# A change to a kernel

A Trainium2 kernel in raw Bass. Each change is traced through the code before it is run; then its result is given, and at the end why.

## The inputs

From the reference program:

~~~python
kernel_name = 'mk_xattn_ffn_d1_seqx_r8_f5f931'
~~~

The reference program's inputs, by name, type and shape:

~~~text
x: float32 [4, 512, 128]
ctx_1024: float32 [4, 77, 128]
L0_xattn_w_q: float32 [128, 128]
L0_xattn_b_q: float32 [128]
L0_xattn_w_kv: float32 [128, 256]
L0_xattn_b_kv: float32 [256]
L0_xattn_w_out: float32 [128, 128]
L0_xattn_b_out: float32 [128]
L0_ffn_gate_w: float32 [8, 128]
L0_ffn_gate_b: float32 [8]
L0_ffn_w1: float32 [8, 128, 176]
L0_ffn_b1: float32 [8, 176]
L0_ffn_w3: float32 [8, 128, 176]
L0_ffn_b3: float32 [8, 176]
L0_ffn_w2: float32 [8, 176, 128]
L0_ffn_b2: float32 [8, 128]
L0_ffn_sw1: float32 [128, 176]
L0_ffn_sb1: float32 [176]
L0_ffn_sw3: float32 [128, 176]
L0_ffn_sb3: float32 [176]
L0_ffn_sw2: float32 [176, 128]
L0_ffn_sb2: float32 [128]
~~~

## The kernel

This version passes the check below. Parts that the changes do not touch are left out, as marked.

~~~python
from contextlib import ExitStack
import concourse.bass as bass
from concourse import mybir
from concourse.alu_op_type import AluOpType as ALU
B, S, D, Z = 4, 512, 128, 77
HEADS, HD = 16, 8
E, HID = 8, 176
P = 128
NT = S // P
HZ = HEADS * Z
NZC = -(-HZ // P)
HZP = NZC * P
HALF = HZ // 2
QUART = HZ // 4
VC = HD + 1
VW_W = HEADS * VC
WIN_HEADS = 11
NFC = -(-(E + 1) * HID // P)
NEC = E * HID // P
FP = NFC * P
BANK = 512
EPS = 1e-5
MASK = 1e12
GW = 96
REP = 3 * Z
CHUNKS = list(range(NEC, NFC)) + list(range(NEC))
assert NEC * P == E * HID
C_ID, C_HM, C_TRI, C_ZM, C_LT = 0, P, P + HEADS, P + HEADS + Z, P + HEADS + Z + NZC * HEADS
C_END = C_LT + E * E
V_BQ, V_BK, V_BV, V_B1, V_B3 = 0, 1, 2, 3, 3 + NFC
V_BO = V_B3 + NFC
V_GB = V_BO + D
V_END = V_GB + E
def build(nc, x, ctx_t, ctx_rep, w_q, w_kv, w_out, gate_wt, w1, w3, w2, b2, vecs, consts, sel_rows, out):
    f32, f32r = mybir.dt.float32, mybir.dt.float32r
    ACT = mybir.ActivationFunctionType
    AX = mybir.AxisListType.X
    st = ExitStack()
    with st:
        def sb(name, cols, dt=f32):
            return st.enter_context(nc.sbuf_tensor(name, [P, cols], dt))
        def bank(name, n=1):
            return st.enter_context(nc.psum_tensor(name, [P, n * BANK], f32))
        def sem(name):
            return st.enter_context(nc.semaphore(name))
# ... lines 46 to 91 left out
        rwt = sb("rwt", S, f32r)
# ... lines 93 to 112 left out
        def tile_of(ap, t):
            return ap[:, t * P:(t + 1) * P]
        def turn_bank(f, g):
            return ps_t if f is not None else (ps_t, ps_u, ps_v)[g]
        def lg_banks(f, half):
            return ps_rby if f is None and half % 2 else ps_lg
        def group(g):
            return range(4 * g, min(4 * g + 4, NZC))
        def routed(n):
            return CHUNKS[n] < NEC
        NSH = NFC - NEC
        def h_slot(n):
            return n % 3 if n else 3
        SPLIT = list(range(3, 8))
        AIDED = [2, 8, 9, 10, 11]
        ALONE = [n for n in range(NFC) if routed(n) and n not in AIDED]
        def before(chunks, n):
            return sum(1 for i in chunks if i < n)
# ... lines 131 to 153 left out
        gate_ready, gchain, gexp_ready, gsub_ready = sem("gate_ready"), sem("gchain"), sem("gexp_ready"), sem("gsub_ready")
        rw_ready, rwt_ps_ready, rwt_ready = (sem(n) for n in ("rw_ready", "rwt_ps_ready", "rwt_ready"))
        u_ready, u_moved = sem("u_ready"), sem("u_moved")
        v_ready, p_ready = sem("v_ready"), sem("p_ready")
        t_ready, rb_ready, pr_ready, h_ready = sem("t_ready"), sem("rb_ready"), sem("pr_ready"), sem("h_ready")
# ... lines 159 to 162 left out
        N_KV_IN, N_ATTN_IN, N_FFN_IN, N_PADS = 3, 3, 10, 12
        def pipeline(engine, first, both, last):
            first()
            with engine.Fori(1, B) as a:
                both(a, a - 1)
            last(B - 1)
        def spread_keys(engine, kb, k, a):
            return engine.tensor_tensor(kb[:, :].rearrange("p (h z) -> p h z", h=HEADS),
                                        k[:, bass.ds(a * Z, Z)].bitcast(f32).unsqueeze(1).broadcast_to([P, HEADS, Z]),
                                        cst[:, C_HM:C_HM + HEADS].unsqueeze(2).broadcast_to([P, HEADS, Z]), ALU.mult)
# ... lines 173 to 196 left out
            def fetch(b):
                sp.wait_ge(vp_ready, 3 * b)
                sp.dma_start(rep_cur[:, :], ctx_rep[:, bass.ds(b * REP, REP)]).then_inc(rep_in, 16)
                sp.wait_ge(ln1_done, b * NT + NT)
                sp.wait_ge(xt_ps_ready, b)
                sp.dma_start(xn1[:, :], x_all[:, bass.ds(b * S, S)]).then_inc(xn1_in, 16)
            def store(b):
                sp.wait_ge(y_moved, b + 2)
                sp.dma_start(out[b, :, :], y_sb[:, :]).then_inc(out_done, 16)
# ... lines 206 to 221 left out
            def rstd_step(out_, in_):
                return pool.tensor_tensor(out_, in_, mhalf[:, 0:in_.shape[1]], ALU.pow)
            def rstd2_step(a):
                pool.wait_ge(ln2_eps, a + 1)
                rstd_step(rstd2[:, :], veps2[:, :]).then_inc(ln2_rstd, 1)
            def keys(a):
                pool.wait_ge(mx_ready, 2 * NT * a + 1)
                spread_keys(pool, kb_hi, k_hi, a).then_inc(kb_ready, 1)
                spread_keys(pool, kb_lo, k_lo, a).then_inc(kb_ready, 1)
            def values(a, g):
                c0, n = group(g)[0], len(group(g))
                pool.wait_ge(v_moved, 3 * a + g + 1)
                pool.tensor_tensor(vw4[:, c0:c0 + n, :, 0:HD],
                                   v_sb[:, c0 * P:(c0 + n) * P].rearrange("p (c h v) -> p c h v", c=n, v=HD),
                                   cst[:, C_ZM + c0 * HEADS:C_ZM + (c0 + n) * HEADS]
                                   .rearrange("p (c h) -> p c h", c=n).unsqueeze(3).broadcast_to([P, n, HEADS, HD]),
                                   ALU.mult).then_inc(vw_ready, 1)
            def weights():
                third = slice(64, 96)
                pool.wait_ge(w_his, 1)
                pool.wait_ge(ln1_rstd, 2)
                pool.tensor_tensor(b2_st[third, :], b2_sb[third, :], b2_st[third, :].bitcast(f32), ALU.subtract).then_inc(w_split, 1)
                pool.wait_ge(w_split, 1)
                for i, (lo, w, hi) in enumerate(((w1_lo, w1_sb, w1_hi), (w3_lo, w3_sb, w3_hi), (w2_lo, w2_sb, w2_hi))):
                    pool.wait_ge(w_his, 2 + i)
                    pool.tensor_tensor(lo[:, :], w[:, :], hi[:, :].bitcast(f32), ALU.subtract).then_inc(w_split, 1)
            def multiply(f, n):
                pool.wait_ge(p_ready, f * NFC + n + 3)
                pool.wait_ge(rb_moved, f * len(AIDED) + before(AIDED, n) + 2)
                pool.wait_ge(h_ready, f * NFC + n - 1)
                pool.tensor_tensor(pr_sb[n % 2][:, :], rb_sb[:, :], p_sb[n % 2][:, :], ALU.mult).then_inc(pr_aided, 1)
            def lower(f, n):
                k = f * NFC + n
                pool.wait_ge(h_hi_ready, f * len(SPLIT) + before(SPLIT, n) + 1)
                pool.wait_ge(down_done, k + 1)
                pool.tensor_tensor(h_lo[n % 3][:, :], h_sb[h_slot(n)][:, :], h_hi[n % 3][:, :].bitcast(f32),
                                   ALU.subtract).then_inc(h_lo_ready, 1)
# ... lines 259 to 277 left out
            def both(a, f):
                keys(a)
                for g in range(3):
                    values(a, g)
                multiply(f, 2)
                for n in SPLIT:
                    lower(f, n)
                multiply(f, 8)
                multiply(f, 9)
                rstd2_step(a)
                multiply(f, 10)
                multiply(f, 11)
            def last(f):
                for n in range(NFC):
                    if n in SPLIT:
                        lower(f, n)
                    if n in AIDED:
                        multiply(f, n)
            pipeline(pool, first, both, last)
        @block.scalar
        def _(act):
# ... lines 299 to 302 left out
            def weights(i):
                if i == 0:
                    act.wait_ge(ffn_in, 16 * N_FFN_IN)
                    act.wait_ge(pads, N_PADS)
                    act.activation(w2_sb[:, NEC * P:FP], w2_sb[:, NEC * P:FP], ACT.Copy, scale=0.5).then_inc(w2_half, 1)
                    act.activation(b2_st[:, :], b2_sb[:, :], ACT.Copy).then_inc(w_his, 1)
                if i == 2:
                    act.wait_ge(w2_half, 1)
                hi, w = ((w1_hi, w1_sb), (w3_hi, w3_sb), (w2_hi, w2_sb), (sel, sel_sb))[i]
                act.activation(hi[:, :], w[:, :], ACT.Copy).then_inc(w_his, 1)
            def normalise_2(a, tiles):
                act.wait_ge(ln2_shift, a)
                for t in tiles:
                    act.activation(tile_of(xn2, t), tile_of(x1, t), ACT.Identity,
                                   bias=nmr2[:, t:t + 1], scale=rstd2[:, t:t + 1]).then_inc(xn2_ready, 1)
            def move_xt(a):
                act.wait_ge(xt_ps_ready, a + 1)
                act.activation(xt[:, :], ps_t[:, :], ACT.Copy).then_inc(xt_ready, 1)
            def q_upper(a):
                act.wait_ge(q_ps_ready, a + 1)
                act.activation(q_hi[:, :], ps_m[:, :], ACT.Identity, bias=bq).then_inc(q_hi_ready, 1)
            def move_values(a, g):
                n = len(group(g)) * P
                act.wait_ge(vp_ready, 3 * a + g + 1)
                act.wait_ge(vw_ready, 3 * a + 1)
                act.activation(v_sb[:, g * BANK:g * BANK + n], (ps_m if g == 1 else ps_t)[:, 0:n], ACT.Copy).then_inc(v_moved, 1)
            def exps(a, half):
                t, g = divmod(half, 2)
                part = lg[t % 2][:, g * HALF:(g + 1) * HALF]
                act.wait_ge(lg_sub, a * 2 * NT + half + 2)
                act.activation(part, part, ACT.Exp).then_inc(exp_done, 1)
            def move_pt(a, t, g, f):
                cols = min(BANK, HZP - g * BANK)
                act.wait_ge(pt_ps_ready, a * 3 * NT + 3 * t + g + 1)
                if t >= 2 and g == 0:
                    act.wait_ge(av_ready, a * NT + t - 1)
                act.activation(pt[t % 2][:, g * BANK:g * BANK + cols], turn_bank(f, g)[:, 0:cols], ACT.Copy).then_inc(pt_moved, 1)
            def move_aot(a):
                act.wait_ge(aot_ps_ready, a + 1)
                act.activation(aot[:, :], ps_t[:, :], ACT.Identity, bias=bv).then_inc(aot_ready, 1)
            def move_x2(a):
                act.wait_ge(x2_ps_ready, a + 1)
                act.activation(x2t[:, :], ps_t[:, :], ACT.Copy).then_inc(x2_ready, 1)
            def x2_upper(f):
                act.wait_ge(x2_ps_ready, f + 1)
                act.wait_ge(v_ready, f * NFC + 1)
                act.activation(x2t_hi[:, :], ps_t[:, :], ACT.Copy).then_inc(x2_hi_ready, 1)
            def router_exp(f):
                act.wait_ge(gsub_ready, f + 1)
                act.activation(ge[:, :], ge[:, :], ACT.Exp).then_inc(gexp_ready, 1)
            def move_rwt(f):
                act.wait_ge(rwt_ps_ready, f + 1)
                act.activation(rwt[:, :], ps_t[:, :], ACT.Copy).then_inc(rwt_ready, 1)
            def u_step(f, n):
                k, c = f * NFC + n, CHUNKS[n]
                act.wait_ge(u_ready, k + 1)
                act.wait_ge(p_ready, k + 1)
                act.activation(u_sb[n % 2][:, :], ps_u[:, :], ACT.Identity, bias=vec[:, V_B1 + c:V_B1 + c + 1]) \
                    .then_inc(u_moved, 1)
            def move_rb(f, n):
                if n not in AIDED:
                    return
                e = f * NEC + n - NSH
                act.wait_ge(rb_ready, e + 1)
                act.wait_ge(pr_aided, f * len(AIDED) + before(AIDED, n) + 1)
                act.activation(rb_sb[:, :], ps_rb[:, :], ACT.Copy).then_inc(rb_moved, 1)
            def tanh_step(f, n):
                act.wait_ge(p_ready, f * NFC + n + 3)
                act.activation(t_sb[n % 2][:, :], p_sb[n % 2][:, :], ACT.Tanh, scale=0.5).then_inc(t_ready, 1)
            def upper(f, n):
                if n not in SPLIT:
                    return
                k = f * NFC + n
                act.wait_ge(h_ready, k + 1)
                act.wait_ge(down_done, k + 1)
                act.activation(h_hi[n % 3][:, :], h_sb[h_slot(n)][:, :], ACT.Copy).then_inc(h_hi_ready, 1)
            def move_y(f):
                act.wait_ge(down_done, f * NFC + NFC + 3)
                act.wait_ge(out_done, 16 * f + 16)
                act.activation(y_sb[:, :], ps_y[:, :], ACT.Copy).then_inc(y_moved, 1)
            def first():
                move_xt(0)
                q_upper(0)
                move_values(0, 0)
                move_values(0, 1)
                exps(0, 0)
                move_values(0, 2)
                exps(0, 1)
                for t in range(NT):
                    for g in range(3):
                        move_pt(0, t, g, None)
                    if t < NT - 1:
                        exps(0, 2 * t + 2)
                        exps(0, 2 * t + 3)
                    weights(t)
                move_aot(0)
                move_x2(0)
                x2_upper(0)
                router_exp(0)
                u_step(0, 0)
                tanh_step(0, 0)
            def both(a, f):
                move_xt(a)
                u_step(f, 1)
                q_upper(a)
                move_values(a, 0)
                tanh_step(f, 1)
                u_step(f, 2)
                move_values(a, 1)
                tanh_step(f, 2)
                u_step(f, 3)
                move_rwt(f)
                exps(a, 0)
                move_values(a, 2)
                move_rb(f, 2)
                tanh_step(f, 3)
                exps(a, 1)
                for t in range(NT):
                    n = 4 + t
                    u_step(f, n)
                    move_pt(a, t, 0, f)
                    move_pt(a, t, 1, f)
                    upper(f, n - 1)
                    if t < NT - 1:
                        exps(a, 2 * t + 2)
                    move_pt(a, t, 2, f)
                    tanh_step(f, n)
                    if t < NT - 1:
                        exps(a, 2 * t + 3)
                u_step(f, 8)
                upper(f, 7)
                move_aot(a)
                tanh_step(f, 8)
                for n in range(9, NFC):
                    u_step(f, n)
                    move_rb(f, n - 1)
                    if n == 11:
                        normalise_2(a, range(0, 2))
                    if n == 12:
                        move_x2(a)
                        x2_upper(a)
                    tanh_step(f, n)
                    if n == 11:
                        normalise_2(a, range(2, NT))
                router_exp(a)
                u_step(a, 0)
                tanh_step(a, 0)
                move_y(f)
            def last(f):
                for n in range(1, NFC):
                    u_step(f, n)
                    upper(f, n - 1)
                    if n > 3:
                        move_rb(f, n - 1)
                    tanh_step(f, n)
                    if n == 3:
                        move_rwt(f)
                        move_rb(f, 2)
                move_y(f)
            pipeline(act, first, both, last)
        @block.vector
        def _(dve):
            for s, credit in ((lg_sub, 1), (mx_ready, 1), (vw_ready, 1), (p_ready, 2), (pr_ready, 1), (down_done, 3), (rb_moved, 1), (pr_aided, 1)):
                dve.sem_inc(s, credit)
            def stats1_step(tiles):
                for t in tiles:
                    dve.bn_stats(stats1[:, 6 * t:6 * t + 6], tile_of(x_all, t)).then_inc(ln1_stats, 1)
            def ln1(tiles):
                for t in tiles:
                    dve.wait_ge(ln1_stats, t + 1)
                    dve.bn_aggr(mv1[:, 2 * t:2 * t + 2], stats1[:, 6 * t:6 * t + 6]).then_inc(ln1_mv, 1)
                t0, t1 = tiles[0], tiles[-1] + 1
                dve.wait_ge(ln1_mv, t1)
                dve.tensor_scalar(veps1[:, t0:t1], mv1[:, 2 * t0:2 * t1].rearrange("p (t s) -> p t s", s=2)[:, :, 1], EPS, None,
                                  ALU.add).then_inc(ln1_eps, 1)
            def normalise1(part, tiles):
                dve.wait_ge(ln1_rstd, part + 1)
                if part == 1:
                    dve.wait_ge(xb_ready, 1)
                for t in tiles:
                    dve.tensor_scalar(tile_of(xn1 if part == 0 else x_all, t), tile_of(x_all, t), mv1[:, 2 * t:2 * t + 1],
                                      rstd1[:, t:t + 1], ALU.subtract, ALU.mult).then_inc(ln1_done, 1)
            def q_lower(a):
                dve.wait_ge(q_hi_ready, a + 1)
                dve.scalar_tensor_tensor(q_lo[:, :], ps_m[:, :], bq, q_hi[:, :].bitcast(f32),
                                         ALU.add, ALU.subtract).then_inc(q_lo_ready, 1)
            def logits(a, half, f):
                t, g = divmod(half, 2)
                k = a * 2 * NT + half
                dst = lg[t % 2][:, g * HALF:(g + 1) * HALF].rearrange("p (a h z) -> p a h z", a=2, z=Z)
                m = mx[:, g * 8:g * 8 + 8].rearrange("p (a h) -> p a h", a=2)
                src = lg_banks(f, half)[:, :].rearrange("p (a n) -> p a n", a=2)[:, :, 0:QUART].rearrange("p a (h z) -> p a h z", z=Z)
                dve.wait_ge(lg_ready, k + 1)
                if half >= 4:
                    dve.wait_ge(pt_ps_ready, a * 3 * NT + 3 * (t - 1))
                if t == 0:
                    dve.tensor_tensor(dst, src, cst[:, C_TRI:C_TRI + Z].unsqueeze(1).unsqueeze(1).broadcast_to([P, 2, 4, Z]),
                                      ALU.subtract).then_inc(lg_masked, 1)
                    src = dst
                    dve.wait_ge(lg_masked, 2 * a + g + 1)
                dve.tensor_reduce(m, src, AX, ALU.max).then_inc(mx_ready, 1)
                dve.wait_ge(mx_ready, k + 2)
                dve.tensor_tensor(dst, src, m.unsqueeze(3).broadcast_to([P, 2, 4, Z]), ALU.subtract).then_inc(lg_sub, 1)
            def normalise(a, pr):
                src = ps_m[:, 0:2 * VW_W].rearrange("p (t h v) -> p t h v", t=2, v=VC)
                rd = rden[:, :].rearrange("p (t h) -> p t h", t=2)
                dve.wait_ge(av_ready, a * NT + 2 * pr + 2)
                dve.reciprocal(rd, src[:, :, :, HD]).then_inc(rden_ready, 1)
                dve.wait_ge(rden_ready, 2 * a + pr + 1)
                dve.tensor_tensor(ao[:, 2 * pr * P:2 * (pr + 1) * P].rearrange("p (t h v) -> p t h v", t=2, v=HD),
                                  src[:, :, :, 0:HD], rd.unsqueeze(3).broadcast_to([P, 2, HEADS, HD]),
                                  ALU.mult).then_inc(ao_ready, 1)
            def residual(a):
                dve.wait_ge(proj_ready, a + 1)
                dve.wait_ge(xb_ready, 1)
                dve.tensor_tensor(x1[:, :], ps_m[:, :], xb_all[:, bass.ds(a * S, S)], ALU.add).then_inc(x1_ready, 1)
            def stats2_step(a):
                dve.wait_ge(x1_ready, a + 1)
                for t in range(NT):
                    dve.bn_stats(stats2[:, 6 * t:6 * t + 6], tile_of(x1, t)).then_inc(ln2_stats, 1)
            def ln2(a):
                dve.wait_ge(ln2_stats, a * NT + NT)
                dve.memset(spare[:, :], 0.0)
                for t in range(NT):
                    dve.bn_aggr(mv2[:, 2 * t:2 * t + 2], stats2[:, 6 * t:6 * t + 6]).then_inc(ln2_mv, 1)
                dve.wait_ge(ln2_mv, a * NT + NT)
                dve.tensor_scalar(veps2[:, :], mv2[:, :].rearrange("p (t s) -> p t s", s=2)[:, :, 1], EPS, None,
                                  ALU.add).then_inc(ln2_eps, 1)
            def normalise2(a):
                dve.wait_ge(ln2_rstd, a + 1)
                for t in range(NT):
                    dve.tensor_scalar(tile_of(xn2, t), tile_of(x1, t), mv2[:, 2 * t:2 * t + 1], rstd2[:, t:t + 1],
                                      ALU.subtract, ALU.mult).then_inc(xn2_ready, 1)
            def shift2(a):
                dve.wait_ge(ln2_rstd, a + 1)
                dve.scalar_tensor_tensor(nmr2[:, :], mv2[:, :].rearrange("p (t s) -> p t s", s=2)[:, :, 0], -1.0,
                                         rstd2[:, :], ALU.mult, ALU.mult).then_inc(ln2_shift, 1)
            def x2_lower(f):
                dve.wait_ge(x2_hi_ready, f + 1)
                dve.tensor_tensor(x2t_lo[:, :], ps_t[:, :], x2t_hi[:, :].bitcast(f32), ALU.subtract).then_inc(x2_lo_ready, 1)
            LINKS = 12
            def link(f, i, ins):
                ins.then_inc(gchain, 1)
                dve.wait_ge(gchain, f * LINKS + i)
            def per_token(ap):
                return ap[:, :].unsqueeze(2).broadcast_to([P, NT, E])
            def tok(ap):
                return ap[:, :].rearrange("p (t e) -> p t e", t=NT)
            def router_scores(f):
                scores = ps_m[:, 0:NT * GW].rearrange("p (t n) -> p t n", t=NT)[:, :, 0:E]
                dve.wait_ge(gate_ready, f + 1)
                link(f, 1, dve.tensor_reduce(gmax[:, :], scores, AX, ALU.max))
                dve.tensor_tensor(tok(ge), scores, per_token(gmax), ALU.subtract).then_inc(gsub_ready, 1)
            def router_softmax(f):
                dve.wait_ge(gexp_ready, f + 1)
                link(f, 2, dve.tensor_reduce(gsum[:, :], tok(ge), AX, ALU.add))
                link(f, 3, dve.reciprocal(grec[:, :], gsum[:, :]))
                link(f, 4, dve.tensor_tensor(tok(gs), tok(ge), per_token(grec), ALU.mult))
                link(f, 5, dve.tensor_tensor(tok(gbias), tok(gs),
                                             vec[:, V_GB:V_GB + E].unsqueeze(1).broadcast_to([P, NT, E]), ALU.add))
            def router_compare(f):
                mine = tok(gbias).unsqueeze(3).broadcast_to([P, NT, E, E])
                others = tok(gbias).unsqueeze(2).broadcast_to([P, NT, E, E])
                dve.tensor_tensor(cgt[:, :].rearrange("p (t e f) -> p t e f", e=E, f=E), others, mine, ALU.is_gt)
                last = dve.tensor_tensor(ceq[:, :].rearrange("p (t e f) -> p t e f", e=E, f=E), others, mine, ALU.is_equal)
                last.then_inc(gchain, 1)
            def router_choose(f):
                dve.wait_ge(gchain, f * LINKS + 6)
                eqt = ceq[:, :].rearrange("p (t n) -> p t n", t=NT)
                link(f, 7, dve.tensor_tensor(eqt, eqt, cst[:, C_LT:C_LT + E * E].unsqueeze(1).broadcast_to([P, NT, E * E]), ALU.mult))
                link(f, 8, dve.tensor_tensor(cgt[:, :], cgt[:, :], ceq[:, :], ALU.add))
                link(f, 9, dve.tensor_reduce(rank[:, :], cgt[:, :].rearrange("p (n f) -> p n f", f=E), AX, ALU.add))
                link(f, 10, dve.tensor_scalar(chosen[:, :], rank[:, :], 2.0, None, ALU.is_lt))
                link(f, 11, dve.tensor_tensor(tok(gs), tok(gs), tok(chosen), ALU.mult))
                link(f, 12, dve.tensor_copy(rw_hi[:, :], gs[:, :]))
                hi = tok(rw_hi).bitcast(f32)
                dve.tensor_copy(rw3[:, :, 0:E], hi)
                dve.tensor_copy(rw3[:, :, 64:64 + E], hi)
                dve.tensor_tensor(rw3[:, :, 32:32 + E], tok(gs), hi, ALU.subtract).then_inc(rw_ready, 1)
            def p_step(f, n):
                k, c = f * NFC + n, CHUNKS[n]
                dve.wait_ge(v_ready, k + 2)
                dve.wait_ge(u_moved, k + 2)
                if n >= 2:
                    dve.wait_ge(t_ready, k - 1)
                    if not routed(n - 2):
                        dve.wait_ge(h_ready, k - 1)
                dve.scalar_tensor_tensor(p_sb[n % 2][:, :], ps_v[:, :], vec[:, V_B3 + c:V_B3 + c + 1],
                                         u_sb[n % 2][:, :], ALU.add, ALU.mult).then_inc(p_ready, 1)
            def multiply(f, n):
                if n in ALONE:
                    k, e = f * NFC + n, f * NEC + n - NSH
                    dve.wait_ge(h_ready, k - 1)
                    dve.wait_ge(p_ready, k + 3)
                    dve.wait_ge(rb_ready, e + 1)
                    dve.tensor_tensor(pr_sb[n % 2][:, :], ps_rb[:, :], p_sb[n % 2][:, :], ALU.mult).then_inc(pr_ready, 1)
            def gate(f, n):
                k, src = f * NFC + n, p_sb[n % 2]
                if n in ALONE:
                    dve.wait_ge(pr_ready, f * len(ALONE) + before(ALONE, n) + 2)
                if n in AIDED:
                    dve.wait_ge(pr_aided, f * len(AIDED) + before(AIDED, n) + 2)
                if routed(n):
                    src = pr_sb[n % 2]
                dve.wait_ge(t_ready, k + 1)
                dve.wait_ge(down_done, k + 1)
                dve.scalar_tensor_tensor(h_sb[h_slot(n)][:, :], t_sb[n % 2][:, :], 1.0, src[:, :],
                                         ALU.add, ALU.mult).then_inc(h_ready, 1)
            def first():
                dve.wait_ge(x0_in, 16)
                stats1_step(range(0, NT))
                ln1(range(0, NT))
                normalise1(0, range(0, NT))
                dve.wait_ge(k_bias, 1)
                dve.tensor_copy(k_hi[:, :], k_f[:, :]).then_inc(k_split, 1)
                dve.wait_ge(k_split, 1)
                dve.tensor_tensor(k_lo[:, :], k_f[:, :], k_hi[:, :].bitcast(f32), ALU.subtract).then_inc(k_split, 1)
                dve.wait_ge(attn_in, 16 * N_ATTN_IN)
                dve.wait_ge(k_split, 2)
                spread_keys(dve, kb_lo, k_lo, 0).then_inc(kb_lo_ready, 1)
                dve.tensor_copy(vw4[:, :, :, HD], cst[:, C_ZM:C_ZM + NZC * HEADS].rearrange("p (c h) -> p c h", c=NZC)) \
                    .then_inc(ones_ready, 1)
                q_lower(0)
                logits(0, 0, None)
                logits(0, 1, None)
                for t in range(NT):
                    if t < NT - 1:
                        logits(0, 2 * t + 2, None)
                    if t == 2:
                        normalise(0, 0)
                    if t < NT - 1:
                        logits(0, 2 * t + 3, None)
                    if t == 0:
                        dve.wait_ge(x_in, 16)
                        stats1_step(range(NT, 2 * NT))
                    if t == 1:
                        stats1_step(range(2 * NT, B * NT))
                        ln1(range(NT, B * NT))
                normalise(0, 1)
                residual(0)
                stats2_step(0)
                ln2(0)
                normalise1(1, range(NT, 2 * NT))
                normalise2(0)
                x2_lower(0)
                router_scores(0)
                p_step(0, 0)
                normalise1(1, range(2 * NT, B * NT))
            def both(a, f):
                router_softmax(f)
                gate(f, 0)
                p_step(f, 1)
                router_compare(f)
                q_lower(a)
                router_choose(f)
                p_step(f, 2)
                logits(a, 0, f)
                gate(f, 1)
                p_step(f, 3)
                logits(a, 1, f)
                gate(f, 2)
                for t in range(NT):
                    n = 4 + t
                    if t == 2:
                        normalise(a, 0)
                    multiply(f, n - 1)
                    gate(f, n - 1)
                    if t < NT - 1:
                        logits(a, 2 * t + 2, f)
                    p_step(f, n)
                    if t < NT - 1:
                        logits(a, 2 * t + 3, f)
                normalise(a, 1)
                multiply(f, 7)
                gate(f, 7)
                p_step(f, 8)
                p_step(f, 9)
                gate(f, 8)
                residual(a)
                stats2_step(a)
                ln2(a)
                p_step(f, 10)
                gate(f, 9)
                shift2(a)
                p_step(f, 11)
                gate(f, 10)
                p_step(f, 12)
                gate(f, 11)
                x2_lower(a)
                multiply(f, 12)
                gate(f, 12)
                router_scores(a)
                p_step(a, 0)
            def last(f):
                gate(f, 0)
                p_step(f, 1)
                router_softmax(f)
                router_compare(f)
                p_step(f, 2)
                router_choose(f)
                gate(f, 1)
                p_step(f, 3)
                gate(f, 2)
                for n in range(4, NFC):
                    if n - 1 in ALONE:
                        multiply(f, n - 1)
                        gate(f, n - 1)
                    p_step(f, n)
                    if n - 1 in AIDED:
                        gate(f, n - 1)
                multiply(f, NFC - 1)
                gate(f, NFC - 1)
            pipeline(dve, first, both, last)
        @block.tensor
        def _(pe):
            pe.sem_inc(v_ready, 1)
            def three(dst, hi, lo, mhi, mlo, start=True, stop=True):
                pe.matmul(dst, hi, mhi, start=start, stop=False)
                pe.matmul(dst, hi, mlo, start=False, stop=False)
                return pe.matmul(dst, lo, mhi, start=False, stop=stop)
            def transposes(src):
                for t in range(NT):
                    last = pe.transpose(tile_of(ps_t, t), tile_of(src, t), ident)
                return last
            pe.wait_ge(kv_in, 16 * N_KV_IN)
            pe.matmul(ps_t[:, 0:B * Z], wkv_sb[:, 0:D], ctx_sb[:, :], start=True, stop=True).then_inc(k_proj, 1)
            pe.wait_ge(k_bias, 1)
            def turn_x(a):
                if type(a) is int:
                    pe.wait_ge(attn_in, 16 * N_ATTN_IN)
                    pe.wait_ge(ln1_done, NT)
                else:
                    pe.wait_ge(xn1_in, 16 * a)
                transposes(xn1).then_inc(xt_ps_ready, 1)
            def queries(a, f):
                pe.wait_ge(xt_ready, a + 1)
                if f is not None:
                    pe.wait_ge(gsub_ready, f + 1)
                pe.matmul(ps_m[:, :], wq_sb[:, :], xt[:, :], start=True, stop=True).then_inc(q_ps_ready, 1)
            def values(a, g, f):
                if g == 0:
                    if type(a) is not int:
                        pe.wait_ge(rep_in, 16 * a)
                    pe.wait_ge(xt_ready, a + 1)
                elif g == 1:
                    pe.wait_ge(q_hi_ready, a + 1)
                    pe.wait_ge(q_lo_ready, a + 1)
                elif f is not None:
                    pe.wait_ge(rwt_ready, f + 1)
                else:
                    pe.wait_ge(v_moved, 3 * a + 1)
                dst = ps_m if g == 1 else ps_t
                for c in group(g):
                    o = c * P % Z
                    last = pe.matmul(tile_of(dst, c - 4 * g), rep_cur[:, o:o + P], wkv_sb[:, D:2 * D], start=True, stop=True)
                last.then_inc(vp_ready, 1)
            def logits(a, half, f):
                t, g = divmod(half, 2)
                k = a * 2 * NT + half
                if half == 0:
                    if f is None:
                        pe.wait_ge(kb_ready, 1)
                        pe.wait_ge(kb_lo_ready, 1)
                    else:
                        pe.wait_ge(kb_ready, 2 * a + 1)
                    pe.wait_ge(q_hi_ready, a + 1)
                    pe.wait_ge(q_lo_ready, a + 1)
                if f is not None:
                    pe.wait_ge(lg_sub, k + 1)
                elif half >= 2:
                    pe.wait_ge(lg_sub, k)
                for i in range(2):
                    cols = slice(g * HALF + i * QUART, g * HALF + (i + 1) * QUART)
                    last = three(lg_banks(f, half)[:, i * BANK:i * BANK + QUART], tile_of(q_hi, t), tile_of(q_lo, t), kb_hi[:, cols], kb_lo[:, cols])
                last.then_inc(lg_ready, 1)
            def turn_probs(a, t, g, f):
                k = a * 3 * NT + 3 * t + g
                if g == 0:
                    pe.wait_ge(exp_done, a * 2 * NT + 2 * t + 2)
                    if t == 0:
                        pe.wait_ge(v_moved, 3 * a + 3)
                if f is not None:
                    pe.wait_ge(pt_moved, k + 1)
                elif t > 0:
                    pe.wait_ge(pt_moved, k - 1)
                for c in group(g):
                    last = pe.transpose(tile_of(turn_bank(f, g), c - 4 * g), tile_of(lg[t % 2], c), ident)
                last.then_inc(pt_ps_ready, 1)
            def weigh(a, t):
                pe.wait_ge(pt_moved, a * 3 * NT + 3 * t + 4)
                if t == 0:
                    pe.wait_ge(vw_ready, 3 * a + 4)
                    pe.wait_ge(ones_ready, 1)
                if t == 2:
                    pe.wait_ge(ao_ready, 2 * a + 1)
                o = (t % 2) * VW_W
                for c in range(NZC):
                    w0 = 0 if c == 0 else min(c * P // Z, HEADS - WIN_HEADS) * VC
                    w1_ = VW_W if c == 0 else w0 + WIN_HEADS * VC
                    last = pe.matmul(ps_m[:, o + w0:o + w1_], tile_of(pt[t % 2], c),
                                     vw[:, c * VW_W + w0:c * VW_W + w1_], start=(c == 0), stop=(c == NZC - 1))
                last.then_inc(av_ready, 1)
            def turn_ao(a):
                pe.wait_ge(ao_ready, 2 * a + 2)
                transposes(ao).then_inc(aot_ps_ready, 1)
            def project(a):
                pe.wait_ge(aot_ready, a + 1)
                pe.wait_ge(wo_in, 16)
                for t in range(NT):
                    last = pe.matmul(tile_of(ps_m, t), tile_of(aot, t), wo_sb[:, :], start=True, stop=True)
                last.then_inc(proj_ready, 1)
            def turn_x2(a):
                pe.wait_ge(xn2_ready, a * NT + NT)
                transposes(xn2).then_inc(x2_ps_ready, 1)
            def router(a):
                pe.wait_ge(x2_ready, a + 1)
                pe.wait_ge(ffn_in, 16 * N_FFN_IN)
                for t in range(NT):
                    last = pe.matmul(ps_m[:, t * GW:(t + 1) * GW], tile_of(x2t, t), gw_sb[:, :], start=True, stop=True)
                last.then_inc(gate_ready, 1)
            def up_u(f, n):
                k, c = f * NFC + n, CHUNKS[n]
                pe.wait_ge(u_moved, k + 1)
                three(ps_u[:, :], tile_of(w1_hi, c), tile_of(w1_lo, c), x2t_hi[:, :], x2t_lo[:, :]).then_inc(u_ready, 1)
            def up_v(f, n):
                k, c = f * NFC + n, CHUNKS[n]
                pe.wait_ge(p_ready, k + 2)
                three(ps_v[:, :], tile_of(w3_hi, c), tile_of(w3_lo, c), x2t_hi[:, :], x2t_lo[:, :]).then_inc(v_ready, 1)
            def spread(f, n):
                if n - 1 in AIDED:
                    pe.wait_ge(rb_moved, f * len(AIDED) + before(AIDED, n - 1) + 2)
                else:
                    pe.wait_ge(pr_ready, f * len(ALONE) + before(ALONE, n) + 1)
                pe.matmul(ps_rb[:, :], tile_of(sel, CHUNKS[n]), rwt[:, :], start=True, stop=True).then_inc(rb_ready, 1)
            def down(f, n, start=False, stop=False):
                c = CHUNKS[n]
                if start:
                    pe.wait_ge(y_moved, f + 1)
                if n in SPLIT:
                    pe.wait_ge(h_lo_ready, f * len(SPLIT) + before(SPLIT, n) + 1)
                else:
                    pe.wait_ge(h_ready, f * NFC + n + 1)
                    return pe.matmul(ps_y[:, :], tile_of(w2_sb, c), h_sb[h_slot(n)][:, :], start=start, stop=stop).then_inc(down_done, 1)
                return three(ps_y[:, :], tile_of(w2_hi, c), tile_of(w2_lo, c), h_hi[n % 3][:, :], h_lo[n % 3][:, :],
                             start=start, stop=stop).then_inc(down_done, 1)
            def bias_and_residual(f):
                pe.wait_ge(rwt_ready, f + 1)
                pe.matmul(ps_y[:, :], b2_st[:, :], rwt[:, :], start=False, stop=False)
                for t in range(NT):
                    pe.matmul(tile_of(ps_y, t), tile_of(x1, t), ident, start=False, stop=False)
            def turn_rw(a, f):
                pe.wait_ge(rw_ready, f + 1)
                if a is not None:
                    pe.wait_ge(v_moved, 3 * a + 1)
                transposes(rw).then_inc(rwt_ps_ready, 1)
            def first():
                turn_x(0)
                queries(0, None)
                logits(0, 0, None)
                logits(0, 1, None)
                for g in range(3):
                    values(0, g, None)
                for t in range(NT):
                    if t < NT - 1:
                        logits(0, 2 * t + 2, None)
                        logits(0, 2 * t + 3, None)
                    for g in range(3):
                        turn_probs(0, t, g, None)
                    weigh(0, t)
                turn_ao(0)
                project(0)
                turn_x2(0)
                start_up(0)
            def start_up(a):
                router(a)
                pe.wait_ge(w_split, 4)
                pe.wait_ge(x2_hi_ready, a + 1)
                pe.wait_ge(x2_lo_ready, a + 1)
                up_u(a, 0)
                up_v(a, 0)
            def both(a, f):
                turn_x(a)
                up_u(f, 1)
                up_v(f, 1)
                queries(a, f)
                values(a, 0, f)
                up_u(f, 2)
                up_v(f, 2)
                values(a, 1, f)
                logits(a, 0, f)
                up_u(f, 3)
                turn_rw(a, f)
                up_v(f, 3)
                down(f, 0, start=True)
                bias_and_residual(f)
                spread(f, 2)
                values(a, 2, f)
                logits(a, 1, f)
                up_u(f, 4)
                spread(f, 3)
                up_v(f, 4)
                turn_probs(a, 0, 0, f)
                logits(a, 2, f)
                turn_probs(a, 0, 1, f)
                down(f, 1)
                turn_probs(a, 0, 2, f)
                logits(a, 3, f)
                weigh(a, 0)
                for t in range(1, NT - 1):
                    n = 4 + t
                    up_u(f, n)
                    spread(f, n - 1)
                    turn_probs(a, t, 0, f)
                    logits(a, 2 * t + 2, f)
                    turn_probs(a, t, 1, f)
                    down(f, n - 3)
                    up_v(f, n)
                    turn_probs(a, t, 2, f)
                    logits(a, 2 * t + 3, f)
                    weigh(a, t)
                up_u(f, 7)
                spread(f, 6)
                turn_probs(a, NT - 1, 0, f)
                up_v(f, 7)
                turn_probs(a, NT - 1, 1, f)
                down(f, 4)
                turn_probs(a, NT - 1, 2, f)
                weigh(a, NT - 1)
                for n in range(8, NFC):
                    up_u(f, n)
                    spread(f, n - 1)
                    down(f, n - 3)
                    up_v(f, n)
                    if n == 8:
                        turn_ao(a)
                    if n == 9:
                        project(a)
                    if n == 12:
                        turn_x2(a)
                down(f, 10)
                spread(f, 12)
                start_up(a)
                down(f, 11)
                down(f, 12, stop=True)
            def last(f):
                for n in range(1, NFC):
                    up_u(f, n)
                    if n >= 4:
                        spread(f, n - 1)
                    if n >= 5:
                        down(f, n - 3)
                    up_v(f, n)
                    if n == 2:
                        down(f, 0, start=True)
                    if n == 3:
                        down(f, 1)
                        turn_rw(None, f)
                        bias_and_residual(f)
                        spread(f, 2)
                spread(f, 12)
                down(f, 10)
                down(f, 11)
                down(f, 12, stop=True)
            pipeline(pe, first, both, last)
def kernel(**inputs):
    import numpy as np
    import concourse.bacc as bacc
    from concourse.bass_utils import run_bass_kernel_spmd
    a = {k: np.asarray(v) for k, v in inputs.items()}
    f = np.float32
    def rows(v, n):
        flat = np.concatenate([v.reshape(-1), np.zeros(n * P - v.size, f)])
        return flat.reshape(n, P).T
    x = a["x"].reshape(B, NT, P, D).transpose(0, 2, 1, 3).reshape(B, P, NT * D)
    ctx = a["ctx_1024"].transpose(2, 0, 1)
    ctx_t = ctx.reshape(D, B * Z)
    ctx_rep = np.concatenate([ctx, ctx, ctx], axis=2).reshape(D, B * REP)
    def up(w, sw):
        return np.concatenate([w.transpose(1, 0, 2).reshape(D, E * HID), sw], axis=1)
    w2 = np.concatenate([a["L0_ffn_w2"].reshape(E * HID, D), a["L0_ffn_sw2"], np.zeros((FP - (E + 1) * HID, D), f)])
    w2 = w2.reshape(NFC, P, D).transpose(1, 0, 2).reshape(P, FP)
    b1 = np.concatenate([a["L0_ffn_b1"].reshape(-1), a["L0_ffn_sb1"]])
    b3 = np.concatenate([a["L0_ffn_b3"].reshape(-1), a["L0_ffn_sb3"]])
    vecs = np.concatenate([
        a["L0_xattn_b_q"][:, None], a["L0_xattn_b_kv"][:D, None], a["L0_xattn_b_kv"][D:, None], rows(b1, NFC), rows(b3, NFC),
        np.broadcast_to(a["L0_xattn_b_out"], (P, D)), np.broadcast_to(a["L0_ffn_gate_b"], (P, E)),
    ], axis=1)
    zrow = np.arange(HZP).reshape(NZC, P).T // Z
    consts = np.concatenate([
        np.eye(P, dtype=f),
        (np.arange(P)[:, None] // HD == np.arange(HEADS)).astype(f),
        np.where(np.arange(Z)[None, :] >= np.arange(P)[:, None], f(MASK), f(0)),
        (zrow[:, :, None] == np.arange(HEADS)).astype(f).reshape(P, NZC * HEADS),
        np.broadcast_to(np.tril(np.ones((E, E), f), -1).reshape(-1), (P, E * E)),
    ], axis=1)
    sel_rows = np.where(np.arange(NEC * P)[None, :] // HID == np.arange(E)[:, None], f(0.5), f(0))
    arrays = {
        "x": x, "ctx_t": ctx_t, "ctx_rep": ctx_rep, "w_q": a["L0_xattn_w_q"], "w_kv": a["L0_xattn_w_kv"],
        "w_out": a["L0_xattn_w_out"], "gate_wt": a["L0_ffn_gate_w"].T,
        "w1": up(a["L0_ffn_w1"], a["L0_ffn_sw1"]), "w3": up(a["L0_ffn_w3"], a["L0_ffn_sw3"]), "w2": w2,
        "b2": np.concatenate([a["L0_ffn_b2"], a["L0_ffn_sb2"][None]]), "vecs": vecs, "consts": consts, "sel_rows": sel_rows,
    }
    arrays = {k: np.ascontiguousarray(v) for k, v in arrays.items()}
    nc = bacc.Bacc("TRN2", target_bir_lowering=False, num_devices=1)
    args = [nc.dram_tensor(k, v.shape, mybir.dt.from_np(v.dtype), kind="ExternalInput").ap() for k, v in arrays.items()]
    out = nc.dram_tensor("out", (B, D, S), mybir.dt.float32, kind="ExternalOutput").ap()
# ... lines 1009 to 1012 left out
~~~

## The check

Each version is built for the chip and then run in the instruction-level simulator with its race detector on. The run must end, and the outputs must be finite and agree with the reference within bounds. A version can fail by a data race, a semaphore race, a deadlock, NaN or inf, wrong values, a read of memory that it has not written, or a refusal by the build. The simulator fills memory that was never written with NaN and refuses most reads of bytes that still belong to an earlier tile.

## Change 1, to the kernel above

~~~diff
--- before.py
+++ after.py
@@ -388,18 +388,20 @@
                 exps(0, 0)
                 move_values(0, 2)
                 exps(0, 1)
+                exps(0, 2)
+                exps(0, 3)
                 for t in range(NT):
                     for g in range(3):
                         move_pt(0, t, g, None)
-                    if t < NT - 1:
-                        exps(0, 2 * t + 2)
-                        exps(0, 2 * t + 3)
+                    if t < NT - 2:
+                        exps(0, 2 * t + 4)
+                        exps(0, 2 * t + 5)
                     weights(t)
                 move_aot(0)
                 move_x2(0)
                 x2_upper(0)
+                u_step(0, 0)
                 router_exp(0)
-                u_step(0, 0)
                 tanh_step(0, 0)
             def both(a, f):
                 move_xt(a)
@@ -444,8 +446,8 @@
                     tanh_step(f, n)
                     if n == 11:
                         normalise_2(a, range(2, NT))
+                u_step(a, 0)
                 router_exp(a)
-                u_step(a, 0)
                 tanh_step(a, 0)
                 move_y(f)
             def last(f):
@@ -625,13 +627,14 @@
                 q_lower(0)
                 logits(0, 0, None)
                 logits(0, 1, None)
-                for t in range(NT):
-                    if t < NT - 1:
-                        logits(0, 2 * t + 2, None)
-                    if t == 2:
+                logits(0, 2, None)
+                logits(0, 3, None)
+                for t in range(NT):
+                    if t < NT - 2:
+                        logits(0, 2 * t + 4, None)
+                        logits(0, 2 * t + 5, None)
+                    if t == 1:
                         normalise(0, 0)
-                    if t < NT - 1:
-                        logits(0, 2 * t + 3, None)
                     if t == 0:
                         dve.wait_ge(x_in, 16)
                         stats1_step(range(NT, 2 * NT))
@@ -677,18 +680,18 @@
                 gate(f, 7)
                 p_step(f, 8)
                 p_step(f, 9)
-                gate(f, 8)
                 residual(a)
                 stats2_step(a)
+                gate(f, 8)
+                p_step(f, 10)
                 ln2(a)
-                p_step(f, 10)
                 gate(f, 9)
                 shift2(a)
                 p_step(f, 11)
                 gate(f, 10)
                 p_step(f, 12)
+                x2_lower(a)
                 gate(f, 11)
-                x2_lower(a)
                 multiply(f, 12)
                 gate(f, 12)
                 router_scores(a)
@@ -697,10 +700,10 @@
                 gate(f, 0)
                 p_step(f, 1)
                 router_softmax(f)
+                p_step(f, 2)
                 router_compare(f)
-                p_step(f, 2)
+                gate(f, 1)
                 router_choose(f)
-                gate(f, 1)
                 p_step(f, 3)
                 gate(f, 2)
                 for n in range(4, NFC):
@@ -829,6 +832,8 @@
                 pe.wait_ge(p_ready, k + 2)
                 three(ps_v[:, :], tile_of(w3_hi, c), tile_of(w3_lo, c), x2t_hi[:, :], x2t_lo[:, :]).then_inc(v_ready, 1)
             def spread(f, n):
+                if n == NSH:
+                    pe.wait_ge(rwt_ready, f + 1)
                 if n - 1 in AIDED:
                     pe.wait_ge(rb_moved, f * len(AIDED) + before(AIDED, n - 1) + 2)
                 else:
@@ -862,12 +867,14 @@
                 logits(0, 1, None)
                 for g in range(3):
                     values(0, g, None)
-                for t in range(NT):
-                    if t < NT - 1:
-                        logits(0, 2 * t + 2, None)
-                        logits(0, 2 * t + 3, None)
+                logits(0, 2, None)
+                logits(0, 3, None)
+                for t in range(NT):
                     for g in range(3):
                         turn_probs(0, t, g, None)
+                    if t < NT - 2:
+                        logits(0, 2 * t + 4, None)
+                        logits(0, 2 * t + 5, None)
                     weigh(0, t)
                 turn_ao(0)
                 project(0)
@@ -894,17 +901,18 @@
                 turn_rw(a, f)
                 up_v(f, 3)
                 down(f, 0, start=True)
+                logits(a, 1, f)
+                spread(f, 2)
                 bias_and_residual(f)
-                spread(f, 2)
                 values(a, 2, f)
-                logits(a, 1, f)
                 up_u(f, 4)
                 spread(f, 3)
                 up_v(f, 4)
+                down(f, 1)
                 turn_probs(a, 0, 0, f)
                 logits(a, 2, f)
                 turn_probs(a, 0, 1, f)
-                down(f, 1)
+                down(f, 2)
                 turn_probs(a, 0, 2, f)
                 logits(a, 3, f)
                 weigh(a, 0)
@@ -915,7 +923,7 @@
                     turn_probs(a, t, 0, f)
                     logits(a, 2 * t + 2, f)
                     turn_probs(a, t, 1, f)
-                    down(f, n - 3)
+                    down(f, n - 2)
                     up_v(f, n)
                     turn_probs(a, t, 2, f)
                     logits(a, 2 * t + 3, f)
@@ -925,13 +933,16 @@
                 turn_probs(a, NT - 1, 0, f)
                 up_v(f, 7)
                 turn_probs(a, NT - 1, 1, f)
-                down(f, 4)
+                down(f, 5)
                 turn_probs(a, NT - 1, 2, f)
+                up_u(f, 8)
                 weigh(a, NT - 1)
                 for n in range(8, NFC):
-                    up_u(f, n)
+                    if n > 8:
+                        up_u(f, n)
                     spread(f, n - 1)
-                    down(f, n - 3)
+                    if n > 8:
+                        down(f, n - 3)
                     up_v(f, n)
                     if n == 8:
                         turn_ao(a)
~~~

### Trace

1. Hunks in order.
 - ACT `first`: `exps(0, 2)` and `exps(0, 3)` precede the `move_pt` loop, later exps shift by one tile (`lg`, `exp_done`). `u_step(0, 0)` precedes `router_exp(0)`.
 - ACT `both`: the same swap with `a`.
 - DVE `first`: logits 2, 3 hoisted, pairs `2t+4`, `2t+5`; `normalise(0, 0)` at t == 1 (`lg`, `mx`, `ps_m`).
 - DVE `both`: `residual`/`stats2_step` before `gate(f, 8)`; `p_step(f, 10)` before `ln2`; `x2_lower` before `gate(f, 11)`.
 - DVE `last`: `p_step(f, 2)` before compare, `gate(f, 1)` before choose.
 - PE `spread`: new `rwt_ready` wait at n == NSH.
 - PE `first`: logits one tile ahead (`ps_lg`, `ps_rby`).
 - PE `both`: `logits(a, 1)` and `spread(f, 2)` before `bias_and_residual`; downs earlier; `up_u(f, 8)` before the last weigh.

2. Constants: NZC=10, HZ=1232, NEC=11, NFC=13, NSH=2, ALONE=[3,4,5,6,7,12]. Credits: lg_sub 1, mx_ready 1, vw_ready 1, p_ready 2, down_done 3, pr_ready, rb_moved, pr_aided and v_ready 1. Those of `u_moved`, `pt_moved` and `y_moved` are partly left out; their waits fit 1 each and are unchanged.

3. `first`, PE against DVE. Even halves use `ps_lg`, odd halves `ps_rby`. PE half 2 waits lg_sub ≥ 2: credit plus sub 0, which follows the last reader of `ps_lg` on DVE. Half 4 waits 4 (subs 0..2), half 7 waits 7 (subs 0..5). Each overwritten bank is free.
 `lg[0]` reuse: DVE half 4 waits `pt_ps_ready` ≥ 3, and PE has turned tile 0 before issuing logits 4. Half 6 waits 6, met by tile 1's three turns, again issued first. The waits for exps 2 and 3, lg_sub ≥ 4 and 5, are met by subs that need no `move_pt`. Exps 4 and 5 need the turns of tile 0: g=0 and g=1 use free banks, and for t=0 with f None there is no pt_moved wait. No cycle.

4. Does `normalise(0, 0)` at t == 1 block? It waits av_ready ≥ 2. PE runs turns of t=1, logits 6 and 7, then `weigh(0, 1)`. DVE has issued logits 6, 7 before the normalise, so PE is not held. `weigh(0, 2)` waits ao_ready ≥ 1, so `ps_m` is not overwritten under the read at its first half.
 The DVE `ln1(range(NT, B * NT))` now lies behind that normalise. Could Pool need it first? `weigh(0, 0)` needs vw_ready 4, and in the old order `logits(0, 4)` lay behind `weigh(0, 0)` and before `ln1`, so Pool's values already had to precede it. `weigh(0, 1)` additionally needs ACT `weights(0)`, which waits `pads` ≥ 12; the lines that raise `pads` are left out, so that one edge is not judged. `ffn_in` is a DMA count.

5. ACT swap. `u_step(a, 0)` waits u_ready 13a+1 and p_ready 13a+1, i.e. p steps through (f, 11). PE reaches `up_u(a, 0)` after router, x2_hi_ready and x2_lo_ready; `x2_upper` precedes on ACT and `x2_lower` needs only that. Nothing there waits for `gexp_ready`; its reader is `router_softmax`, in the next body. The `ge` handoff still goes by gsub_ready and gexp_ready.

6. DVE `both`, n = 8..12. `residual` waits for `project`, PE trip n=9, behind `spread(8)`, `down(6)`, `up_v(9)`. `spread(8)` needs multiply 7; `down(6)` needs lower 6; `up_v(9)` waits p_ready 11, steps 0..8. All precede, and gate 8 is not among them.
 `gate(8)` waits down_done 9: six downs, 0..5, done. `p_step(10)` waits v_ready 12 and u_moved 12; `up_v(10)` waits p steps 0..9 and `down(7)`. Pool's `multiply(9)` wants h_ready 8, met by gate 7; `rstd2_step` follows it and needs `ln2`, while `multiply(10)` behind it is needed only by gate 10. No cycle.
 Is `t_sb[0]` safe? `tanh_step(10)` waits p_ready 13, p step 10 done, and gate 8 still precedes that step in the strict FIFO; its read of `p_sb[0]`'s consumer is closed by gate 8's pr_aided wait.
 `ln2` keeps its ln2_stats wait, and `stats2_step` keeps x1_ready.

7. `x2_lower` before gate 11: it waits x2_hi_ready. `x2_upper` needs v_ready 13a+1, all `up_v` through 12, so PE no longer reads `x2t_lo`. ACT reaches it after `move_rb(11)`, which needs four aided multiplies (2, 8, 9, 10); `multiply(10)` needs h_ready 9, gate 8. PE's `down(9)` needs gate 9. Gate 11 is in none of these. `ps_t` is next written by `turn_x`, or after the last trip by `turn_rw`, after start_up's x2_lo_ready wait.

8. `last`: `p_step(2)` waits t_ready for tanh 0 and h_ready for gate 0, both earlier. `router_compare` follows link 5's wait; `router_choose` waits gchain 6. `p_step(3)` waits h_ready for gate 1, still before it. `tanh_step(2)` overwrites `t_sb[0]` after gate 0. PE's `turn_rw` follows `up_v(3)`, which needs only p steps 0..2, and `down(1)`, which needs gate 1.

9. `spread(f, 2)` formerly gained `rwt` from the bias wait; the new `pe.wait_ge(rwt_ready, f + 1)` replaces it. ACT reaches `move_rwt` after `u_step(3)`, before `exps(a, 0)`. `logits(a, 1)` before it waits lg_sub k+1, sub of half 0, which DVE issues after `router_choose` and p step 2. `ps_rb` and `ps_lg` are separate; `ps_y` still starts with `down(0, start=True)`. pr_ready 6f+1 proves the previous reader finished, and logits(1, 0)'s lg_sub ≥ 9 closes the first pass's `ps_rby` reads.

10. Downs: 0, 1, 2, then n-2 = 3, 4, then 5, then n=9..12 give 6..9, then 10, 11, 12: each once, in order. `down(2)` sits before `turn_probs(a, 0, 2)` and waits gate 2; that needs Pool's multiply 2, behind values, with `move_values(a, 2)` and `move_rb(2)` earlier on ACT. `down(3)` needs upper 3, on ACT before exps 2, and gate 3, fed by `spread(3)`, already issued. `down(4)` needs upper 4 after `move_pt(a, 1, 1)`, whose turn is issued just before. `down(5)` needs upper 5, in ACT's t=2 trip. Pool lower n waits n-2 downs, satisfied each time.

11. `up_u(f, 8)` before `weigh(a, 3)` waits u_moved 8f-style count for step 7. ACT issues `u_step(7)` first in its t=3 trip. Turns use `ps_t` when f is set, so `ps_u` has no other user. The loop skips only the repeated up_u 8 and down 5.

12. Weighing: no printed wait is left unmet and no removed order lacks a substitute. The riskiest new access is the read of `rwt` by the advanced `spread(f, 2)`, closed by the added `pe.wait_ge(rwt_ready, f + 1)`. The left-out pads order is a residual doubt. A pass is forecast.

Verdict before the run: it passes the check (chance of passing: 88 in 100).

### Result

The version passed the check.

## Why change 1 passed

A near version failed with a data race:

~~~text
RaceCondition: Single-core race (core 0)
READ(rwt) without proper synchronization with prior op WRITE(rwt) which is Activation instruction #48, but this READ is only synchronized with Activation instructions through #44.
Prior Instruction I-449 : ACT Activation wait:S[rwt_ps_ready]>=R[Activation_Activation_pipeline_fori_400_i_snap_403] out=[dt.float32r@rwt_set:[[512, 128], [1, 512]]] in=[dt.float32@ps_t_set:[[512, 128], [1, 512]], 0, 1, 0] func=ActivationFunctionType.Copy  update:S[rwt_ready]++1
[cut]
~~~

From that version to this one:

~~~diff
--- before.py
+++ after.py
@@ -833,4 +833,6 @@
                 three(ps_v[:, :], tile_of(w3_hi, c), tile_of(w3_lo, c), x2t_hi[:, :], x2t_lo[:, :]).then_inc(v_ready, 1)
             def spread(f, n):
+                if n == NSH:
+                    pe.wait_ge(rwt_ready, f + 1)
                 if n - 1 in AIDED:
                     pe.wait_ge(rb_moved, f * len(AIDED) + before(AIDED, n - 1) + 2)
~~~

Change 1 moves `spread(f, 2)` ahead of `bias_and_residual(f)` in the tensor engine's `both`. `spread` reads `rwt` in `pe.matmul(ps_rb[:, :], tile_of(sel, CHUNKS[n]), rwt[:, :], ...)`. Before the change, `bias_and_residual` came first and its `pe.wait_ge(rwt_ready, f + 1)` covered both reads. In the new order that wait comes too late.

The other waits before the moved read do not replace it. `spread(f, 2)` waits `pr_ready` ≥ 6f+1, which concerns `ps_rb`. `logits(a, 1, f)` waits on `lg_sub`, a Vector count. Neither follows ScalarE's `move_rwt`. The added lines `if n == NSH: pe.wait_ge(rwt_ready, f + 1)` put the wait back, since NSH is 2.

The near version differs only by those two lines. Its message names READ(rwt) against the WRITE(rwt) of Activation #48, the Copy from `ps_t` that increments `rwt_ready`, with the reader synchronized only through #44. The message as printed does not name the reading instruction. It is likely the matmul of `spread(f, 2)`, the only read of `rwt` that the two lines protect.

The added wait closes no cycle. The engine issues `turn_rw(a, f)` earlier, and `move_rwt(f)` stands before `exps(a, 0)`. The rule, from the code and the message, is that a read of what another engine wrote needs a wait on its producer's increment, or on a count that itself follows the producer's completion, as `down` reads `h_hi` behind `h_lo_ready`; progress of another engine that does not follow the producer is no substitute.

On a chip. No chip run of this version is shown, and a pass in the simulator leaves that open.

The trace in hindsight. The forecast was right. Step 9 decided it, by finding that the added wait replaces the one in `bias_and_residual`.

Step 6 is false at "needed only by gate 10": `move_rb(f, 11)` waits `pr_aided` ≥ 5f+5, so it needs `multiply(10)` too, as step 7 says. Step 10 is false at "whose turn is issued just before": `turn_probs(a, 1, 1)` is issued one trip earlier, before `down(3)`; before `down(4)` comes `turn_probs(a, 2, 1)`. Step 11 is false at "8f-style count": the wait is `u_moved` ≥ 13f+9.

Step 4 left `pads` open, and the pass settles that no deadlock arises there in the simulator. Step 9's "`ps_rb` and `ps_lg` are separate" rests on left-out allocations.

To carry over. When a read moves ahead of a call on the same queue, check whether that call held the only wait on the read's producer, and whether a wait on the same semaphore now stands before the read on every path.
